# A change to a kernel

A Trainium2 kernel in raw Bass. Each change is traced through the code before it is run; then its result is given, and at the end why.

## The inputs

From the reference program:

~~~python
kernel_name = 'mk_decoder_preln_d1_seqx_r8_14fb7f'
~~~

The reference program's inputs, by name, type and shape:

~~~text
x: float32 [8, 128, 256]
ctx_2048: float32 [8, 128, 256]
mask_Bx1x2048_fk1: float32 [8, 1, 256]
L0_attn_w_qkv: float32 [768, 256]
L0_attn_w_out: float32 [256, 256]
L0_attn_w_c1: float32 [64, 256]
L0_attn_w_c2: float32 [1, 64]
L0_xattn_Wq: float32 [128, 128]
L0_xattn_bq: float32 [128]
L0_xattn_Wk: float32 [128, 128]
L0_xattn_bk: float32 [128]
L0_xattn_Wv: float32 [128, 128]
L0_xattn_bv: float32 [128]
L0_ffn_expert_bias: float32 [8]
L0_ffn_gate_w: float32 [8, 256]
L0_ffn_w1: float32 [8, 128, 256]
L0_ffn_w2: float32 [8, 256, 128]
L0_ffn_w3: float32 [8, 128, 256]
L0_ffn_sw1: float32 [128, 256]
L0_ffn_sw2: float32 [256, 128]
L0_ffn_sw3: float32 [128, 256]
~~~

## The kernel

This version passes the check below. Parts that the changes do not touch are left out, as marked.

~~~python
from contextlib import ExitStack
import concourse.bass as bass
from concourse import mybir
import numpy as np
F32 = mybir.dt.float32
BF16 = mybir.dt.bfloat16
ALU = mybir.AluOpType
ACT = mybir.ActivationFunctionType
AX = mybir.AxisListType
P = 128
B, D = 8, 256
PAIRS = B // 2
H = 16
HD1, HD2 = D // H, P // H
# ... lines 15 to 20 left out
SLOTS = 6
# ... lines 22 to 24 left out
MAX_ROW = SLOTS * HD1
A_ROWS, B_ROWS = MAX_ROW, MAX_ROW + 3
HALF, U = P // 2, H // 2
# ... lines 28 to 31 left out
UP0, UP1, MISC, DOWN = 4, 5, 6, 7
PV, SEL = UP0, UP1
KEY_BANK, VALUE_BANK = 2, 3
BOTH, FIRST, SECOND = slice(0, 2), slice(0, 1), slice(1, 2)
TURN0, TURN1 = PAIRS - 1, PAIRS
def columns(batches):
    return slice(P * batches.start, P * batches.stop)
# ... lines 39 to 41 left out
def banks_of(i, batches):
    if batches == FIRST:
        return Banks(1, (0, SEL), 1, None, 1)
    if batches == SECOND:
        return Banks(3, (3, MISC), 3, None, PV)
    if i == PAIRS - 2:
        return Banks(MISC, (MISC, SEL), MISC, DOWN, DOWN)
    return Banks(UP0, (UP0, UP1), UP0, DOWN, DOWN)
PAIR_BANKS = (0, 2, MISC)
SELF_BANKS = (DOWN, MISC)
# ... lines 52 to 66 left out
              ("max", 6, 2, ("max", 14)), ("exp", 4, 0, ("exp", 3)), ("max", 7, 2, ("max", 15)),
              ("exp", 5, 1, ("exp", 4)), ("turn", 0, 0, None), ("exp", 6, 0, ("exp", 5)), ("exp", 7, 1, ("exp", 6)))
FIRST_BANKS = (2, 3, 0, 7)
LEAD = ((0, 1), (2,), (3,), (), (4,), (5,), (6,), (), (7,))
ORDER = (E,) + tuple(range(E))
def wait(engine, sem, count):
    if count > 0:
        engine.wait_ge(sem, count)
def out_bank(j):
    return (1, SEL, MISC, MISC)[j]
def query_bank(c):
# ... lines 78 to 83 stand in the diff
    return (0, 2)[a] if i == PAIRS - 1 else SEL
def turn_bank(i, a):
    if i == PAIRS - 1:
        return (0, 2)[a]
    return (0, MISC)[a]
class Chain:
    def __init__(self, engine, sem, links):
        self.engine, self.sem, self.links = engine, sem, links
    def start(self, turn):
        self.base, self.n = turn * self.links, 0
    def link(self, instruction):
# ... lines 95 to 99 left out
def decoder(nc, x, ctx_in, mask, wqkv, wout, wq, wk, wv, bq, bk, bv, ebias, gate, w13, w2,
            cos, sin, keep_qk, keep_kq, ident, lower, out):
    with ExitStack() as stack:
        def sb(name, shape, dt=F32):
            return stack.enter_context(nc.sbuf_tensor(name, shape, dt))
        def sem(name):
            return stack.enter_context(nc.semaphore(name))
        ps = stack.enter_context(nc.psum_tensor("ps", [P, 8, 512], F32))
# ... lines 108 to 120 left out
        id_b = sb("id_b", [P, P], BF16)
# ... lines 122 to 138 left out
        stack1_own = [sb(f"stack1_{n}", [P, H, D], BF16) for n in "qk"]
        v1 = sb("v1", [P, 2, 2, H, 32])
        max1 = sb("max1", [P, 2, H])
        mrest1 = sb("mrest1", [P, 2, H])
        mparts1 = sb("mparts1", [P, 2, P], BF16)
        mT1 = sb("mT1", [3 * H, D], BF16)
# ... lines 145 to 155 left out
        stack1 = (stack1_own, stack1_second, stack1_own, stack1_own)
        v2t = sb("v2t", [P, 4, P])
        v2 = sb("v2", [P, 4, H, 32])
        max2 = sb("max2", [P, 2, 2, H])
        mrest2 = sb("mrest2", [P, 2, 2, H])
# ... lines 161 to 225 left out
        rope_done = sem("rope_done")
        v1_ready = sem("v1_ready")
        high1 = sem("high1")
        rest1_ready = sem("rest1_ready")
        mid1 = sem("mid1")
        parts1_ready = sem("parts1_ready")
        stack1_ld = sem("stack1_ld")
        scores_a1 = sem("scores_a1")
        max1_done = sem("max1_done")
        mp1_chain = sem("mp1_chain")
# ... lines 236 to 242 stand in the diff
        o1_sb = sem("o1_sb")
        owns = sem("owns")
        placed1 = sem("placed1")
        o1_inverse = sem("o1_inverse")
        attn_ready = sem("attn_ready")
        oproj = sem("oproj")
        x1_ready = sem("x1_ready")
        ln2_chain = sem("ln2_chain")
        xn2_ready = sem("xn2_ready")
        mbcs_ready = sem("mbcs_ready")
# ... lines 253 to 286 left out
        gates_ready = sem("gates_ready")
# ... lines 288 to 314 left out
        def _(sp):
# ... lines 316 to 326 left out
                sp.dma_start(w13_sb[:, first:last], w13[:, first:last]).then_inc(ld_experts, 16)
                sp.dma_start(w2_sb[:, first:last], w2[:, first:last]).then_inc(ld_experts, 16)
            def self_part(j, c):
                sp.wait_ge((high1, mid1, parts1_ready)[c], j)
                if c == 0 and j > 1:
                    sp.wait_ge(scores_b1, 8 * (1, 3)[j - 2])
                for n in range(2):
                    for slot in HOLDS[n][c]:
                        sp.dma_start(stack1[j][n][slot:MAX_ROW:STEP1], parts1[:, c, n, :]).then_inc(stack1_ld, 16)
            def first_part(n, c):
# ... lines 337 to 345 stand in the diff
                    sp.dma_start(stack2[i % 2][n][slot::STEP2].rearrange("r u a t -> r (u a t)"),
                                 parts2[:, c].rearrange("p a t -> p (a t)")).then_inc((q2_ld, k2_ld)[n][i % 2], 16)
            def cross_mask_rows(i):
                for n in range(2):
                    for s in range(2):
                        for a in range(2):
                            rows = d_mrow[n, 2 * i + a, s].rearrange("j (d o) t -> (j d) o t", o=1)
                            sp.dma_start(stack2[i % 2][n][MASK_SLOTS[s]::STEP2, :, a, :],
                                         rows.broadcast_to([2 * HD2, U, D])).then_inc(mask2_ld[i % 2], 16)
            def cross_max(i, a):
                sp.wait_ge(mT2_sb, 2 * i + a + 1)
                for half in range(2):
                    first = HALF * half + MAX_ROW2
                    sp.dma_start(stack2[i % 2][0][first:first + 2 * STEP2 + 1:STEP2, :, a, :],
                                 mT2[HALF * half:HALF * half + 3 * U, a, :]).then_inc(mrow2_ld[a], 16)
# ... lines 361 to 366 left out
            def gates_store(turn, batches=BOTH):
                cols = columns(batches)
                sp.wait_ge(gT_sb, turn + 1)
                sp.dma_start(d_gates[:, cols], gT[:, cols]).then_inc(g_st, 16)
            def gates_load(turn, batches=BOTH):
                cols = columns(batches)
                sp.wait_ge(g_st, 16 * (turn + 1))
                for q in range(E // 2):
                    rows = d_gates[2 * q:2 * q + 2, cols].rearrange("(o e) t -> o e t", o=1)
                    sp.dma_start(g_bc[:, 2 * q:2 * q + 2, cols],
                                 rows.broadcast_to([P, 2, cols.stop - cols.start])).then_inc(g_ld[q], 16)
            def mask_rows_store():
                sp.wait_ge(mrow_copies, 5)
                for n, rows in enumerate((mrow_q, mrow_k)):
                    for j in range(2):
                        sp.dma_start(d_mrow[n, :, :, j].rearrange("b s d t -> b s (d t)"),
                                     rows.rearrange("b (s d) t -> b s (d t)", s=2)).then_inc(mrow_st, 16)
            def body(i, has_experts, has_self, has_next):
                j, s, f = i + 1, i + 2, i - 1
                if has_next:
# ... lines 387 to 399 stand in the diff
                        cross_part(j, 1, c)
                if has_next:
                    sp.wait_ge(v2_proj, j + 1)
                    load_ctx(s)
                    if has_experts:
                        sp.wait_ge(x2_ready, 2 * f + 2)
                    load_masks(s)
                if s + 1 < PAIRS:
                    sp.wait_ge(x1_ready, j + 1)
                    load_x(s + 1)
                if has_self:
                    for c in range(3):
                        cross_part(j, 0, c)
                if has_experts:
# ... lines 414 to 420 stand in the diff
                cols = slice(D * n, D * (n + 1))
                sp.dma_start(wqkv_sb[:, :, cols], wqkv[:, cols].rearrange("(k p) n -> p k n", p=P)
                             ).then_inc(ld_qkv[n], 16)
            load_x(1)
            load_ctx(0)
            load_masks(0)
            first_part(0, 0)
            first_part(0, 1)
            first_part(1, 1)
            first_part(0, 2)
# ... lines 431 to 450 left out
            cross_max(0, 0)
            for c in range(3):
                self_part(2, c)
            cross_mask_rows(1)
            load_ctx(2)
            load_masks(2)
            sp.wait_ge(x1_ready, 2)
            load_x(3)
            cross_part(1, 0, 0)
            cross_max(0, 1)
# ... lines 461 to 467 stand in the diff
            cross_max(PAIRS - 1, 0)
            gates_store(PAIRS - 2)
            gates_load(PAIRS - 2)
            cross_max(PAIRS - 1, 1)
            store(PAIRS - 2)
            store_batch(TURN0, 0)
            store_batch(TURN1, 1)
            sp.wait_ge(out_st, 16 * (PAIRS + 1))
        @block.tensor
        def _(pe):
# ... lines 478 to 486 left out
            def self_project(j, n):
# ... lines 488 to 490 left out
                elif j == 1:
                    pe.wait_ge(rope_read, 1 + n)
                elif n == 1:
                    pe.wait_ge(v1_ready, j + 1)
                elif j == 2:
# ... lines 496 to 513 left out
            def self_max_scores(j, c):
                a, h0 = c // 4, 4 * (c % 4)
                if c == 0:
                    pe.wait_ge(stack1_ld, N_STACK1 * (j + 1))
                if j == 1 and c < 4:
                    if c == 0:
                        pe.wait_ge(qk2_done[1], 1)
                    elif c == 1:
                        pe.wait_ge(v2t_ready, 1)
                    elif c == 2:
                        pe.wait_ge(exp1, 8)
                    else:
                        pe.wait_ge(o1_sb, 2)
                elif j == 1:
# ... lines 528 to 533 stand in the diff
                pe.matmul(bank, id_b[:], keep_sb[:, 0].rearrange("p g s -> p (g s)"), start=True, stop=False,
                          skip_group_check=True)
                for n in range(4):
                    cols = slice(P * a, P * (a + 1))
                    mm = pe.matmul(bank[:, P * n:P * (n + 1)], stack1[j][0][0:A_ROWS, h0 + n, cols],
# ... lines 539 to 555 stand in the diff
                    pe.wait_ge(v1_ready, 1)
                elif c >= len(banks):
                    pe.wait_ge(exp1, 8 * j + c - len(banks) + 1)
                bank = ps[:, banks[c % len(banks)], :]
                pe.matmul(bank, id_b[:], keep_sb[:, 1].rearrange("p g s -> p (g s)"), start=True, stop=False,
                          skip_group_check=True)
                for n in range(4):
                    cols = slice(P * a, P * (a + 1))
                    mm = pe.matmul(bank[:, P * n:P * (n + 1)], stack1[j][1][0:B_ROWS, h0 + n, cols],
                                   stack1[j][0][0:B_ROWS, h0 + n, cols], start=False, stop=(n == 3),
                                   skip_group_check=True)
                mm.then_inc(scores_b1, 1)
            def self_values(j, c):
                a, g = c // 4, c % 4
                pe.wait_ge(exp1, 8 * j + c + 1)
                if c == 0:
                    pe.wait_ge(v1_ready, j + 1)
# ... lines 573 to 578 left out
            def self_place(j, a):
# ... lines 580 to 582 left out
                elif j == 0:
                    pe.wait_ge(rope_read, 3)
                elif j + 1 < PAIRS:
# ... lines 586 to 588 left out
                for q in range(2):
                    for parity in range(2):
                        mm = pe.matmul(ps[HALF * parity:HALF * (parity + 1), (SEL, MISC)[a], D * q:D * (q + 1)],
                                       own1[:, q], o1[:, parity::2, P * a:P * (a + 1)], start=True, stop=True)
                mm.then_inc(placed1, 1)
            def self_project_out(j):
                pe.wait_ge(attn_ready, 2 * j + 2)
                if j == 0:
                    pe.wait_ge(ld_wout, 16)
                    pe.wait_ge(v1_ready, 2)
# ... lines 599 to 611 left out
            def cross_project_values(c):
                if c == 1:
                    pe.wait_ge(max1_done, 16)
# ... lines 615 to 627 left out
            def cross_max_scores(i, a, u, pair, free=None):
# ... lines 629 to 645 left out
                elif i == 0 and a == 1 and u == 1:
                    pe.wait_ge(attn_ready, 4)
                    pe.wait_ge(o1_sb, 4)
                elif i == PAIRS - 1:
                    if a == 0 and u == 0:
                        pe.wait_ge(mT2_sb, 2 * i)
                    elif a == 0 and u > 5:
# ... lines 653 to 655 left out
                elif a == 0 and u < 2:
                    wait(pe, exp2, 16 * i - 1 + u if i else 0)
                elif a == 0 or u < 5:
# ... lines 659 to 661 left out
                for t in range(2):
                    for half in range(2):
                        rows = slice(HALF * half, HALF * (half + 1))
# ... lines 665 to 668 left out
            def cross_turn_max(i, a):
                pe.wait_ge(mparts2_ready, 2 * i + a + 1)
                mT = ps[:, turn_bank(i, a), :].bitcast(BF16)
                for t in range(2):
                    mm = pe.transpose(mT[:, P * t:P * (t + 1)], mparts2[:, a, t], id_b[:])
                mm.then_inc(mT2_ps, 1)
            def cross_exp_scores(i, a, u, pair, free=None):
# ... lines 676 to 680 left out
                elif i == PAIRS - 1:
                    if a == 0 and u == 0:
                        pe.wait_ge(mT2_sb, 2 * i + 1)
                    elif a == 0:
                        pe.wait_ge(exp2, 16 * i + u)
                    elif u == 0:
                        pe.wait_ge(mT2_sb, 2 * i + 2)
                    elif u == 3:
# ... lines 689 to 692 left out
                elif a == 1:
                    pe.wait_ge(exp2, 16 * i + U + max(u - 1, 0))
                elif u == 0 and i == 0:
                    pe.wait_ge(mT2_sb, 1)
                elif u == 0:
                    pe.wait_ge(max2_done, 16 * i + 11)
                elif u < 5 and u != 1:
                    pe.wait_ge(max2_done, 16 * i + (13, 14, 16)[u - 2])
                elif u > 4:
                    pe.wait_ge(exp2, 16 * i + u - 1)
                for t in range(2):
                    for half in range(2):
                        rows = slice(HALF * half, HALF * (half + 1))
# ... lines 706 to 709 left out
            def cross_values(i, a, g, t):
                if t == 0:
                    pe.wait_ge(exp2, 16 * i + U * a + 2 * g + 2)
                    if g == 0:
# ... lines 714 to 716 left out
                        elif i == 0:
                            pe.wait_ge(rope_read, 6)
                        elif i < PAIRS - 1:
# ... lines 720 to 731 left out
            def cross_place(i, a):
# ... lines 733 to 735 left out
                elif a == 1:
                    pe.wait_ge(exp2, 16 * PAIRS)
                elif i == PAIRS - 1:
                    pe.wait_ge(exp2, 16 * i + U)
                elif i == 0:
# ... lines 741 to 748 left out
            def experts_turn(i, batches=BOTH):
                bank, rows = banks_of(i, batches), range(batches.start, batches.stop)
                if batches == BOTH:
                    if i + 3 < PAIRS:
                        pe.wait_ge(rope_read, 2 * (i + 4))
                    elif i + 2 < PAIRS:
# ... lines 755 to 757 left out
                elif batches == FIRST:
# ... lines 759 to 777 left out
            def expert_up(i, n, batches=BOTH):
                e, u, cols = ORDER[n], 9 * i + n, columns(batches)
# ... lines 780 to 797 left out
                for w in range(2):
                    for k in range(KT):
                        mm = pe.matmul(ps[:, banks_of(i, batches).up[n % 2], D * w + cols.start:D * w + cols.stop],
                                       w13_sb[:, e, k, w, :], xn3T[:, k, cols], start=(k == 0), stop=(k == KT - 1))
                mm.then_inc(up, 1)
            def experts_gates(i, batches=BOTH):
                pe.wait_ge(gates_ready, i + 1)
                for a in range(batches.start, batches.stop):
                    mm = pe.transpose(ps[0:E, banks_of(i, batches).gates, D + P * a:D + P * (a + 1)], gates[:, a, :], id_f[:])
                mm.then_inc(g_ps, 1)
            def gates_spread(i, a):
                pe.wait_ge(gates_ready, i + 1)
# ... lines 810 to 823 left out
                    pe.wait_ge(gT_sb, i + 1)
                if n == 0 and batches == FIRST:
                    pe.wait_ge(spread_sb, 2)
                if n == 0 and batches == SECOND:
                    pe.wait_ge(o2_sb, 2 * PAIRS)
                for a in range(batches.start, batches.stop):
                    mm = pe.matmul(ps[:, banks_of(i, batches).down, D * a:D * (a + 1)], hT[:, n % 2, P * a:P * (a + 1)],
                                   w2_sb[:, e, :], start=(n == 0 and a == batches.start), stop=(n == E),
                                   skip_group_check=True)
                mm.then_inc(down, 1)
# ... lines 834 to 839 stand in the diff
                        self_max_scores(s, u)
                    if u >= 2:
                        cross_values(i, 1, (u - 2) // 2, u % 2)
                    if u == 2:
                        cross_place(i, 0)
                    if has_self and not has_next:
# ... lines 846 to 852 stand in the diff
                    if step == 0:
                        for u in LEAD[0]:
                            cross_max_scores(i, 0, u, u % 2)
                    if has_next and step == 0:
                        self_turn(s)
                    if has_experts and step == 0:
                        cross_place(f, 1)
                    if has_next and step == 0:
                        self_project_v(s)
                    if has_self and step < 8:
                        self_exp_scores(j, step, (MISC,))
# ... lines 864 to 868 left out
                    if has_next and step == 2:
                        self_project(s, 0)
                    if has_next and step == 4:
# ... lines 872 to 874 left out
                    if has_experts and step == 7:
                        experts_turn(f)
                    if has_experts and step == 8:
# ... lines 878 to 880 left out
                if has_experts:
                    expert_up(f, 0)
                    experts_gates(f)
                    expert_up(f, 1)
                for k in range(E + 2):
                    if has_experts and k + 2 <= E:
# ... lines 887 to 898 left out
                    if has_experts and k > 0:
                        expert_down(f, k - 1)
                for n, (kind, u, pair) in enumerate(JOBS):
                    if (kind, u) == ("exp", 1):
                        if has_self:
                            pe.wait_ge(qk2_done[0], j + 1)
                        if has_experts:
# ... lines 906 to 915 left out
                    cross_values(i, 0, 3, t)
                second_batch(i, has_self, has_next)
            pe.wait_ge(ld_ident, 16)
            self_turn(0)
            for n in range(2):
                self_project(0, n)
            self_project_v(0)
            self_turn(1)
            self_project_v(1)
            for n in range(2):
# ... lines 926 to 935 stand in the diff
                if step > 0:
                    self_values(0, step - 1)
                if step == 6:
                    self_place(0, 0)
            self_place(0, 1)
            for c in range(4):
                self_max_scores(1, c)
# ... lines 943 to 950 stand in the diff
            for step in range(9):
                if step < 8:
                    self_exp_scores(1, step, (MISC,))
                if step > 0:
                    self_values(1, step - 1)
                for u in FIRST_STEPS[step]:
                    cross_max_scores(0, 0, u, u % 2)
                if step == 1:
                    self_project_v(2)
                if step == 2:
# ... lines 961 to 967 left out
            for kind, u, pair, free in FIRST_JOBS:
# ... lines 969 to 972 left out
                elif kind == "max":
                    cross_max_scores(0, 1, u, pair, free)
                elif kind == "out":
                    self_project_out(1)
                elif kind == "query":
# ... lines 978 to 995 left out
            experts_gates(last - 1)
            expert_up(last - 1, 1)
            for k in range(E + 2):
                if k + 2 <= E:
                    expert_up(last - 1, k + 2)
                for kind, u in LAST_JOBS[k]:
                    if kind == "exp":
                        cross_exp_scores(last, 0, u, 0)
                    elif kind == "max":
# ... lines 1005 to 1049 left out
        def _(act):
            def self_tokens(j):
                act.wait_ge(xT1_ps, j + 1)
                wait(act, up, 9 * (j - 3))
                act.copy(xn1T[:].rearrange("p k s -> p (k s)"), ps[:, UP0, :]).then_inc(xT1_sb, 1)
            def self_values_copy(j):
# ... lines 1056 to 1059 left out
                act.copy(v1[:, j % 2, :, :, 0:HD1], ps[:, value_bank(j), :].rearrange("p (a h d) -> p a h d", a=2, h=H)
                         ).then_inc(v1_ready, 1)
            def first_high_part(n):
                act.wait_ge(rope_done, n + 1)
                act.copy(parts1[:, 0, n], qk1[:, n]).then_inc(first_high[n], 1)
            def first_mid_part(n):
                act.wait_ge(first_rest[n], 1)
                act.copy(parts1[:, 1, n], qk1[:, n]).then_inc(first_mid[n], 1)
            def self_high(j):
                act.wait_ge(rope_done, 2 * j + 2)
                act.wait_ge(stack1_ld, N_STACK1 * j)
                act.copy(parts1[:, 0], qk1[:]).then_inc(high1, 1)
# ... lines 1072 to 1083 stand in the diff
                act.activation(prob1[:, c % 2, :], ps[:, banks[c % len(banks)], :], ACT.Exp,
                               scale=float(HD1) ** -0.5).then_inc(exp1, 1)
            def self_out(j, a):
                act.wait_ge(values1, 8 * j + 4 * a + 4)
                wait(act, placed1, 2 * (j - 1) + a + 1)
                act.copy(o1[:, :, P * a:P * (a + 1)], ps[:, DOWN, :].rearrange("p (g s) -> p g s", g=4)
                         ).then_inc(o1_sb, 1)
            def turn_max(i, a):
                act.wait_ge(mT2_ps, 2 * i + a + 1)
                wait(act, mrow2_ld[a], 32 * i)
                act.copy(mT2[:, a, :], ps[:, turn_bank(i, a), :].bitcast(BF16)[:, 0:D]).then_inc(mT2_sb, 1)
# ... lines 1095 to 1101 left out
            def cross_out(i, a):
                act.wait_ge(values2, 8 * i + 4 * a + 4)
                wait(act, placed2, 2 * i + a)
                act.copy(o2[:].rearrange("p g s -> p (g s)"), ps[:, PV, :]).then_inc(o2_sb, 1)
            def cross_high(c, n):
# ... lines 1107 to 1111 left out
                act.copy(parts2[:, 0], qk2[:]).then_inc(high2[n], 1)
            def cross_mid(c, n):
                act.wait_ge(rest2_ready[n], c + 1)
                act.copy(parts2[:, 1], qk2[:]).then_inc(mid2[n], 1)
            def experts_tokens(i, batches=BOTH):
                cols = columns(batches)
                act.wait_ge(xT3_ps, i + 1)
                act.copy(xn3T[:, :, cols],
                         ps[:, banks_of(i, batches).turn, :].rearrange("p (k s) -> p k s", k=KT)[:, :, cols]
# ... lines 1121 to 1126 left out
            def tanh_up(i, n, batches=BOTH):
                cols = columns(batches)
                act.wait_ge(u_ready, 9 * i + n + 1)
                wait(act, h_ready, 9 * i + max(n - 1, 0))
                act.activation(tanh_u[:, n % 2, cols], u13[:, n % 2, 0, cols], ACT.Tanh, scale=0.5).then_inc(th_ready, 1)
            def spread(a):
                for q in range(2):
                    act.wait_ge(spread_ps, 2 * a + q + 1)
                    act.copy(g_bc[:, 4 * q:4 * q + 4, P * a:P * (a + 1)],
                             ps[:, SPREAD[a][q], :].rearrange("p (e s) -> p e s", e=4)).then_inc(spread_sb, 1)
            def experts_gates(i, batches=BOTH):
                cols = columns(batches)
                act.wait_ge(g_ps, i + 1)
# ... lines 1140 to 1148 stand in the diff
                    cross_out(f, 1)
                if has_next:
                    self_tokens(s)
                for c in range(8):
                    if has_self:
                        self_exponential(j, c, (MISC,))
                    if has_next and c == 2:
                        self_values_copy(s)
                    if has_self and c == 4:
                        self_out(j, 0)
                if has_experts:
                    experts_tokens(f)
                if has_self:
                    self_out(j, 1)
                if has_next:
# ... lines 1164 to 1173 stand in the diff
                    if k == 0:
                        turn_max(i, 0)
                    if has_self and k == 2:
                        cross_high(j, 1)
                    if has_self and k == 3:
                        cross_mid(j, 1)
                    if has_self and k == 6:
                        cross_high(j, 0)
                    if has_self and k == 7:
                        cross_mid(j, 0)
# ... lines 1184 to 1189 left out
                second_batch(i, has_next)
# ... lines 1191 to 1202 left out
            self_tokens(1)
            first_high_part(1)
            for n in range(2):
                first_mid_part(n)
            act.wait_ge(first_high[1], 1)
            for slot in HOLDS[1][0]:
                act.dma_start(stack1[0][1][slot:MAX_ROW:STEP1], parts1[:, 0, 1, :]).then_inc(stack1_ld, 16)
            for j in range(2):
                self_values_copy(j)
            act.dma_start(ebias_sb[:], ebias.broadcast_to([P, E])).then_inc(ld_gate, 16)
# ... lines 1213 to 1221 stand in the diff
                    cross_high(0, 1)
                if c == 3:
                    cross_mid(0, 1)
                if c == 4:
                    self_out(0, 0)
            self_out(0, 1)
            act.wait_ge(mrow_chain, 10)
            for r in (2, 3):
                act.copy(mrow_q[:, 3 * r:3 * r + 3, :], mrow_q[:, 3:6, :]).then_inc(mrow_copies, 1)
# ... lines 1231 to 1240 stand in the diff
                if c == 1:
                    cross_high(1, 1)
                if c == 2:
                    self_values_copy(2)
                if c == 3:
                    cross_mid(1, 1)
                if c == 4:
                    self_out(1, 0)
            self_out(1, 1)
            self_high(2)
            turn_max(0, 0)
            self_mid(2)
            for kind, u, pair, free in FIRST_JOBS:
# ... lines 1254 to 1259 left out
                elif kind == "turn":
# ... lines 1261 to 1271 left out
            experts_gates(last - 1)
# ... lines 1273 to 1301 left out
        def _(pool):
# ... lines 1303 to 1312 left out
            def cross_mask_values(c):
                pool.wait_ge(v2t_ready, c + 1)
                wait(pool, values2, 8 * c)
                for n in range(4):
                    keep = m_col[:, c % 3, n // 2, n % 2:n % 2 + 1].rearrange("p (o u) -> p o u", o=1)
                    ins = nc.gpsimd.tensor_tensor(v2[:, n, :, 0:HD2], v2t[:, n, :].rearrange("p (h d) -> p h d", h=H),
                                                  keep.broadcast_to([P, H, HD2]), ALU.mult)
# ... lines 1320 to 1325 left out
            def expert_product(i, n, batches=BOTH):
                u, cols = 9 * i + n, columns(batches)
                pool.wait_ge(u_ready, u + 1)
                wait(pool, h_ready, 9 * i + max(n - 1, 0))
                nc.gpsimd.tensor_tensor(u_times_u3[:, n % 2, cols], u13[:, n % 2, 0, cols], u13[:, n % 2, 1, cols], ALU.mult
# ... lines 1331 to 1335 left out
            def self_low(j):
                pool.wait_ge(mid1, j)
                pool.wait_ge(rest1_ready, j)
                nc.gpsimd.tensor_tensor(parts1[:, 2], qk1[:], parts1[:, 1], ALU.subtract).then_inc(parts1_ready, 1)
# ... lines 1340 to 1342 left out
            def cross_low(c, n):
                pool.wait_ge(mid2[n], c + 1)
                pool.wait_ge(rest2_ready[n], c + 1)
                nc.gpsimd.tensor_tensor(parts2[:, 2], qk2[:], parts2[:, 1], ALU.subtract).then_inc(parts2_ready[n], 1)
            def body(i, has_experts, has_self, has_next):
                j, s, f = i + 1, i + 2, i - 1
                cross_mask_values(i)
                if has_self:
                    cross_mask_scale(j)
                if has_experts:
# ... lines 1353 to 1363 stand in the diff
                        cross_low(j, 1)
                    if has_self and k == 4:
                        inverse_deviation(1, j)
                    if has_self and k == 7:
                        cross_rest(j, 0)
                    if has_self and k == 8:
                        cross_low(j, 0)
                if s + 1 < PAIRS:
                    inverse_deviation(0, s + 1)
            pool.wait_ge(small_fills, 1)
# ... lines 1374 to 1377 left out
            nc.gpsimd.memset(mparts1[:], 0.0).then_inc(fill_mparts1, 1)
# ... lines 1379 to 1383 left out
            ones = stack1[0][1][MAX_ROW:P].rearrange("r h t -> r (h t)").bitcast(F32)
# ... lines 1385 to 1395 left out
            ones = stack1[1][1][MAX_ROW:P].rearrange("r h t -> r (h t)").bitcast(F32)
# ... lines 1397 to 1437 left out
        def _(dve):
# ... lines 1439 to 1474 left out
            mp1 = Chain(dve, mp1_chain, 3)
            mp2 = Chain(dve, mp2_chain, 3)
            def max_parts(chain, turn, top, rest, part, ready):
                chain.start(turn)
                chain.link(v.tensor_scalar(part[0], top, -1.0, None, ALU.mult))
                chain.link(v.scalar_tensor_tensor(rest, top, -1.0, part[0], ALU.mult, ALU.subtract))
                chain.link(v.tensor_copy(part[1], rest))
                v.tensor_tensor(part[2], rest, part[1], ALU.subtract).then_inc(ready, 1)
                chain.end()
# ... lines 1484 to 1494 left out
                                ps[:, (UP1, UP0)[n], :].rearrange("p (g s) -> p g s", g=4),
                                cos_sb[:].rearrange("p (o s) -> p o s", o=1).broadcast_to([P, 4, P]), ALU.mult)
                v.stream_shuffle(swapped[:, n, :], ps[:, (UP1, UP0)[n], :], [lane ^ U for lane in range(32)]
                                 ).then_inc(rope_read, 1)
            def self_rope_sum(j, n):
                dve.wait_ge(rope_read, 2 * j + n + 1)
                dve.wait_ge(sin_done, 2 * j + n + 1)
                v.tensor_tensor(qk1[:, n, :], qk1[:, n, :], swapped[:, n, :], ALU.add).then_inc(rope_done, 1)
            def self_max(j, c):
                a, h0 = c // 4, 4 * (c % 4)
# ... lines 1505 to 1516 stand in the diff
                dve.wait_ge(placed1, 2 * j + a + 1)
                wait(dve, attn_ready, 2 * j + a)
                v.reciprocal(o1s[:], own[:, 1]).then_inc(o1_inverse, 1)
                dve.wait_ge(o1_inverse, 2 * j + a + 1)
                v.tensor_tensor(attnT[:, :, cols], own[:, 0], o1s[:], ALU.mult).then_inc(attn_ready, 1)
            def self_residual(j):
                dve.wait_ge(oproj, j + 1)
                wait(dve, out_st, 16 * (j - 2))
                v.tensor_tensor(xr[:, j % 3].rearrange("p a d -> p (a d)"), ps[:, out_bank(j), :],
                                x_in[:, j % 2].rearrange("p a d -> p (a d)"), ALU.add).then_inc(x1_ready, 1)
# ... lines 1527 to 1554 left out
            def cross_max(i, a, u, pair):
                bank = PAIR_BANKS[pair]
                dve.wait_ge(scores_a2, 16 * i + U * a + u + 1)
                v.tensor_reduce(max2[:, a].rearrange("p t (j u) -> p j t u", j=2)[:, :, :, u],
                                ps[:, bank:bank + 2, :].rearrange("p j (t s) -> p j t s", t=2), AX.X, ALU.max
                                ).then_inc(max2_done, 1)
            def cross_max_parts(i, a):
# ... lines 1562 to 1564 left out
                parts = mparts2[:, a].rearrange("p t (j r) -> p (t j) r", j=2)
                max_parts(mp2, 2 * i + a, max2[:, a].rearrange("p t (j u) -> p (t j) u", j=2),
                          mrest2[:, a].rearrange("p t (j u) -> p (t j) u", j=2),
                          [parts[:, :, U * c:U * (c + 1)] for c in range(3)], mparts2_ready)
# ... lines 1569 to 1589 left out
            def read_up(i, n, batches=BOTH):
                cols = columns(batches)
# ... lines 1592 to 1594 left out
                src = ps[:, banks_of(i, batches).up[n % 2], :].rearrange("p (w t) -> p w t", w=2)[:, :, cols]
                if ORDER[n] == E:
                    ins = v.tensor_copy(u13[:, n % 2, :, cols], src)
                else:
# ... lines 1599 to 1602 left out
                    gate_row = g_bc[:, ORDER[n]:ORDER[n] + 1, cols]
                    ins = v.tensor_tensor(u13[:, n % 2, :, cols], src,
                                          gate_row.broadcast_to([P, 2, cols.stop - cols.start]), ALU.mult)
                ins.then_inc(u_ready, 1)
            def hidden(i, n, batches=BOTH):
                cols = columns(batches)
# ... lines 1609 to 1611 left out
                v.scalar_tensor_tensor(hT[:, n % 2, cols], tanh_u[:, n % 2, cols], 1.0, u_times_u3[:, n % 2, cols],
                                       ALU.add, ALU.mult).then_inc(h_ready, 1)
            def experts_route(i, batches=BOTH):
# ... lines 1615 to 1633 left out
                v.scalar_tensor_tensor(gates[:, b], rank[:, b], 2.0, score[:, b], ALU.is_lt, ALU.mult
                                       ).then_inc(gates_ready, 1)
                route.end()
            def experts_finish(i, batches=BOTH):
                p = (PAIRS - 1 if batches == SECOND else i) % 3
                dve.wait_ge(down, 9 * (i + 1))
                v.scalar_tensor_tensor(xr[:, p, batches], ps[:, banks_of(i, batches).down, :]
                                       .rearrange("p (a d) -> p a d", a=2)[:, batches], 0.5,
                                       xr[:, p, batches], ALU.mult, ALU.add).then_inc(x3_ready, 1)
            def second_batch(i, has_self, has_next):
                j, s = i + 1, i + 2
# ... lines 1645 to 1653 stand in the diff
                cross_out(i, 0)
                if has_self and not has_next:
                    for u in range(4, 6):
                        cross_max(j, 0, u, 2)
            def body(i, has_experts, has_self, has_next):
                j, s, f = i + 1, i + 2, i - 1
                for u in range(2):
                    cross_max(i, 0, u, u % 2)
                if has_experts:
                    cross_out(f, 1)
                    experts_norm(f)
                for u in range(2, 6):
                    cross_max(i, 0, u, u % 2)
                    if has_next and u in (2, 3):
                        self_rope(s, u - 2)
                    if has_next and u == 4:
# ... lines 1670 to 1673 left out
                cross_max(i, 0, 6, 0)
                if has_experts:
                    experts_route(f)
                cross_max(i, 0, 7, 1)
                cross_max_parts(i, 0)
                if has_experts:
# ... lines 1680 to 1682 left out
                for k in range(E + 1):
                    if has_experts and k < E:
# ... lines 1685 to 1694 left out
                    if has_experts:
                        hidden(f, k)
                    if 3 < k < 8:
                        cross_max(i, 1, k - 4, k % 2)
                if has_experts:
                    experts_finish(f)
                for kind, u, pair in JOBS:
                    if kind == "max":
                        cross_max(i, 1, u, pair)
                cross_max_parts(i, 1)
                second_batch(i, has_self, has_next)
# ... lines 1706 to 1712 left out
            v.tensor_copy(id_b[:], id_f[:]).then_inc(consts, 1)
# ... lines 1714 to 1716 left out
            dve.wait_ge(ld_tables, 32)
            for n in range(2):
                self_rope(0, n)
            for n in range(2):
                self_rope_sum(0, n)
            first_rest_part(dve, v, 1)
            first_low_part(dve, v, 1)
            for n in range(2):
                self_rope(1, n)
            for c in range(8):
# ... lines 1727 to 1733 stand in the diff
            for a in range(2):
                self_normalise(0, a)
            for c in range(4):
# ... lines 1737 to 1747 stand in the diff
            for u in range(8):
                cross_max(0, 0, u, u % 2)
                if u in (1, 3):
                    self_rope(2, u // 2)
                if u in (4, 5):
                    self_rope_sum(2, u - 4)
                if u == 5:
                    self_normalise(1, 0)
            cross_max_parts(0, 0)
            self_normalise(1, 1)
            for kind, u, pair, free in FIRST_JOBS:
                if kind == "max":
                    cross_max(0, 1, u, pair)
# ... lines 1761 to 1773 left out
            for u in (6, 7):
                cross_max(last, 0, u, u - 6)
            cross_max_parts(last, 0)
            experts_route(last - 1)
            cross_max(last, 1, 0, 1)
            read_up(last - 1, 0)
            for k in range(E + 1):
                if 0 < k < E:
                    read_up(last - 1, k + 1)
                for kind, u in LAST_JOBS[k]:
                    if kind == "max":
                        cross_max(last, 1, u, 1)
# ... lines 1786 to 1819 left out
    return cos, sin, keep, np.ascontiguousarray(keep.T), np.eye(P, dtype=np.float32), lower
# ... lines 1821 to 1853 left out
~~~

## The check

Each version is built for the chip and then run in the instruction-level simulator with its race detector on. The run must end, and the outputs must be finite and agree with the reference within bounds. A version can fail by a data race, a semaphore race, a deadlock, NaN or inf, wrong values, a read of memory that it has not written, or a refusal by the build. The simulator fills memory that was never written with NaN and refuses most reads of bytes that still belong to an earlier tile. The race detector takes semaphore waits and drains, with what follows from them, as order. Queue order serves between TensorE's matmuls and transposes, except in the row-tile case below; on another engine it does not order a compute instruction's write after an earlier compute instruction's read, whatever the distance. It also counts as data races, when nothing orders them, two engines on one PSUM bank and 32-partition quadrant, reads included; two matmuls from different row tiles of one tiling mode into one bank and quadrant; and two Pool instructions in which different Q7 cores both read or both write the same 16 partitions, the cores being counted from each operand's start partition. A wait on an engine's compute instruction covers its earlier compute instructions. Most reads of SBUF or PSUM bytes last written under another tensor's name are refused, padding included.

## Change 1, to the kernel above

~~~diff
--- before.py
+++ after.py
@@ -78,6 +78,8 @@
     return (1, SEL, MISC, MISC)[c]
 def self_bank(j, c):
     return FIRST_BANKS[c % 4] if j == 1 else SELF_BANKS[c % 2]
+def row_bank(j, a):
+    return 1 if j == 0 and a == 0 else MISC
 def value_bank(j):
     return (0, 1, UP0, UP0)[j]
 def place_bank(i, a):
@@ -236,7 +238,7 @@
         mparts1_ready = sem("mparts1_ready")
         mT1_ps = sem("mT1_ps")
         mT1_sb = sem("mT1_sb")
-        mrow1_ld = sem("mrow1_ld")
+        mrow1_ld = [sem(f"mrow1_ld{a}") for a in range(2)]
         scores_b1 = sem("scores_b1")
         exp1 = sem("exp1")
         values1 = sem("values1")
@@ -337,9 +339,10 @@
                 sp.wait_ge((first_high, first_mid, first_low)[c][n], 1)
                 for slot in HOLDS[n][c]:
                     sp.dma_start(stack1[0][n][slot:MAX_ROW:STEP1], parts1[:, c, n, :]).then_inc(stack1_ld, 16)
-            def self_max(j):
-                sp.wait_ge(mT1_sb, j + 1)
-                sp.dma_start(stack1[j][0][MAX_ROW:B_ROWS], mT1[:]).then_inc(mrow1_ld, 16)
+            def self_max(j, a):
+                cols = slice(P * a, P * (a + 1))
+                sp.wait_ge(mT1_sb, 2 * j + a + 1)
+                sp.dma_start(stack1[j][0][MAX_ROW:B_ROWS, :, cols], mT1[:, cols]).then_inc(mrow1_ld[a], 16)
             def cross_part(i, n, c):
                 sp.wait_ge((high2, mid2, parts2_ready)[c][n], i + 1)
                 for slot in HOLDS[n][c]:
@@ -387,13 +390,12 @@
                     self_part(s, 0)
                 if has_experts:
                     gates_store(f)
+                if has_experts:
+                    gates_load(f)
+                cross_max(i, 0)
                 if has_next:
                     self_part(s, 1)
-                if has_experts:
-                    gates_load(f)
-                if has_next:
                     self_part(s, 2)
-                cross_max(i, 0)
                 if has_self:
                     cross_mask_rows(j)
                     for c in range(3):
@@ -414,7 +416,8 @@
                     store(f)
                 cross_max(i, 1)
                 if has_next:
-                    self_max(s)
+                    for a in range(2):
+                        self_max(s, a)
             load_x(0)
             sp.dma_start(id_f[:], ident).then_inc(ld_ident, 16)
             for n in range(3):
@@ -461,7 +464,8 @@
             for c in (1, 2):
                 cross_part(1, 0, c)
             load_experts(6, 9)
-            self_max(2)
+            for a in range(2):
+                self_max(2, a)
             for i in range(1, PAIRS - 2):
                 body(i, True, True, True)
             body(PAIRS - 2, True, True, False)
@@ -528,6 +532,8 @@
                     pe.wait_ge(max1_done, 8 + c - 3)
                 elif c == 1 and j > 1:
                     pe.wait_ge(mT2_sb, 2 * (j - 1))
+                elif c == 5 and j > 1:
+                    pe.wait_ge(mT1_sb, 2 * j + 1)
                 elif c > 1:
                     pe.wait_ge(max1_done, 8 * j + c - 1)
                 bank = ps[:, self_bank(j, c), :]
@@ -539,17 +545,18 @@
                                    stack1[j][1][0:A_ROWS, h0 + n, cols], start=False, stop=(n == 3),
                                    skip_group_check=True)
                 mm.then_inc(scores_a1, 1)
-            def self_turn_max(j):
-                pe.wait_ge(mparts1_ready, j + 1)
-                mT = ps[:, MISC, :].bitcast(BF16)
-                for a in range(2):
-                    mm = pe.transpose(mT[:, P * a:P * (a + 1)], mparts1[:, a], id_b[:])
-                mm.then_inc(mT1_ps, 1)
+            def self_turn_max(j, a):
+                pe.wait_ge(mparts1_ready, 2 * j + a + 1)
+                if j == 0 and a == 0:
+                    pe.wait_ge(v1_ready, 2)
+                mT = ps[:, row_bank(j, a), :].bitcast(BF16)
+                pe.transpose(mT[:, P * a:P * (a + 1)], mparts1[:, a], id_b[:]).then_inc(mT1_ps, 1)
             def self_exp_scores(j, c, banks):
                 a, h0 = c // 4, 4 * (c % 4)
+                if c % 4 == 0:
+                    pe.wait_ge(mrow1_ld[a], 16 * (j + 1))
                 if c == 0:
-                    pe.wait_ge(mrow1_ld, 16 * (j + 1))
-                    pe.wait_ge(mT1_sb, j + 1)
+                    pe.wait_ge(mT1_sb, 2 * j + 2)
                     if j < 2:
                         pe.wait_ge(fill_ones[j], 1)
                 elif c == 1 and j == 0:
@@ -834,6 +841,8 @@
             def second_batch(i, has_self, has_next):
                 j, s = i + 1, i + 2
                 for u in range(U + 2):
+                    if has_next and u == 5:
+                        self_turn_max(s, 0)
                     if u < U:
                         cross_exp_scores(i, 1, u, u % 2)
                     if has_next and u < 8:
@@ -846,7 +855,7 @@
                         for n in EARLY[u]:
                             cross_max_scores(j, 0, n, 2)
                 if has_next:
-                    self_turn_max(s)
+                    self_turn_max(s, 1)
             def body(i, has_experts, has_self, has_next):
                 j, s, f = i + 1, i + 2, i - 1
                 for step in range(9):
@@ -926,10 +935,12 @@
                 self_project(1, n)
             pe.wait_ge(consts, 2)
             for c in range(8):
+                if c == 6:
+                    self_turn_max(0, 0)
                 self_max_scores(0, c)
             cross_project_keys(0)
             cross_project_values(0)
-            self_turn_max(0)
+            self_turn_max(0, 1)
             for step in range(9):
                 if step < 8:
                     self_exp_scores(0, step, (MISC, 0))
@@ -943,8 +954,9 @@
             self_project_out(0)
             for c in range(4, 8):
                 self_max_scores(1, c)
+            self_turn_max(1, 0)
             cross_project(0)
-            self_turn_max(1)
+            self_turn_max(1, 1)
             cross_project_keys(1)
             cross_project_values(1)
             self_turn(2)
@@ -1072,12 +1084,14 @@
             def self_mid(j):
                 act.wait_ge(rest1_ready, j)
                 act.copy(parts1[:, 1], qk1[:]).then_inc(mid1, 1)
-            def self_max_row(j):
-                act.wait_ge(mT1_sb, j + 1)
-                act.dma_start(stack1[j][0][MAX_ROW:B_ROWS], mT1[:]).then_inc(mrow1_ld, 16)
-            def self_turn_max(j):
-                act.wait_ge(mT1_ps, j + 1)
-                act.copy(mT1[:], ps[0:3 * H, MISC, :].bitcast(BF16)[:, 0:D]).then_inc(mT1_sb, 1)
+            def self_max_row(j, a):
+                cols = slice(P * a, P * (a + 1))
+                act.wait_ge(mT1_sb, 2 * j + a + 1)
+                act.dma_start(stack1[j][0][MAX_ROW:B_ROWS, :, cols], mT1[:, cols]).then_inc(mrow1_ld[a], 16)
+            def self_turn_max(j, a):
+                cols = slice(P * a, P * (a + 1))
+                act.wait_ge(mT1_ps, 2 * j + a + 1)
+                act.copy(mT1[:, cols], ps[0:3 * H, row_bank(j, a), :].bitcast(BF16)[:, cols]).then_inc(mT1_sb, 1)
             def self_exponential(j, c, banks):
                 act.wait_ge(scores_b1, 8 * j + c + 1)
                 wait(act, values1, 8 * j + c - 1)
@@ -1140,9 +1154,11 @@
                 act.copy(gT[:, cols], ps[0:E, banks_of(i, batches).gates, D + cols.start:D + cols.stop]).then_inc(gT_sb, 1)
             def second_batch(i, has_next):
                 for u in range(U):
+                    if has_next and u == 5:
+                        self_turn_max(i + 2, 0)
                     exponential(i, 1, u, u % 2)
                 if has_next:
-                    self_turn_max(i + 2)
+                    self_turn_max(i + 2, 1)
             def body(i, has_experts, has_self, has_next):
                 j, s, f = i + 1, i + 2, i - 1
                 if has_experts:
@@ -1164,10 +1180,10 @@
                     self_high(s)
                 if has_experts:
                     experts_logits(f)
+                if has_experts:
+                    experts_gates(f)
                 if has_next:
                     self_mid(s)
-                if has_experts:
-                    experts_gates(f)
                 for k in range(E + 1):
                     if has_experts:
                         tanh_up(f, k)
@@ -1213,9 +1229,11 @@
             act.dma_start(gate_sb[:], gate.rearrange("(k p) n -> p k n", p=P)).then_inc(ld_gate, 16)
             act.dma_start(lower_sb[:].rearrange("p e f -> p (e f)"), lower.broadcast_to([P, E * E])).then_inc(ld_gate, 16)
             self_high(1)
+            self_turn_max(0, 0)
+            self_max_row(0, 0)
             self_mid(1)
-            self_turn_max(0)
-            self_max_row(0)
+            self_turn_max(0, 1)
+            self_max_row(0, 1)
             for c in range(8):
                 self_exponential(0, c, (MISC, 0))
                 if c == 1:
@@ -1231,10 +1249,12 @@
             for c in range(3):
                 src = mrow_q[:, c:c + 1, :]
                 act.copy(mrow_k[:, 3 + 3 * c:6 + 3 * c, :], src.broadcast_to([B, 3, D])).then_inc(mrow_copies, 1)
+            self_turn_max(1, 0)
+            self_max_row(1, 0)
             cross_high(0, 0)
             cross_mid(0, 0)
-            self_turn_max(1)
-            self_max_row(1)
+            self_turn_max(1, 1)
+            self_max_row(1, 1)
             self_tokens(2)
             for c in range(8):
                 self_exponential(1, c, (MISC,))
@@ -1353,11 +1373,14 @@
                     inverse_deviation(2, f)
                 if has_next:
                     self_sine(s)
+                    if has_experts:
+                        pool.wait_ge(gates_ready, f + 1)
                     self_rest(s)
-                    self_low(s)
                 for k in range(E + 1):
                     if has_experts:
                         expert_product(f, k)
+                    if has_next and k == 1:
+                        self_low(s)
                     if has_self and k == 2:
                         cross_rest(j, 1)
                     if has_self and k == 3:
@@ -1505,12 +1528,12 @@
                 dve.wait_ge(scores_a1, 8 * j + c + 1)
                 v.tensor_reduce(max1[:, a, h0:h0 + 4], ps[:, self_bank(j, c), :].rearrange("p (g s) -> p g s", g=4),
                                 AX.X, ALU.max).then_inc(max1_done, 1)
-            def self_max_parts(j):
-                dve.wait_ge(max1_done, 8 * (j + 1))
-                if j == 0:
+            def self_max_parts(j, a):
+                dve.wait_ge(max1_done, 8 * j + 4 * (a + 1))
+                if j == 0 and a == 0:
                     dve.wait_ge(fill_mparts1, 1)
-                parts = mparts1[:, :, 0:3 * H].rearrange("p t (c h) -> p t c h", c=3)
-                max_parts(mp1, j, max1[:], mrest1[:], [parts[:, :, c] for c in range(3)], mparts1_ready)
+                max_parts(mp1, 2 * j + a, max1[:, a], mrest1[:, a],
+                          [mparts1[:, a, H * c:H * (c + 1)] for c in range(3)], mparts1_ready)
             def self_normalise(j, a):
                 cols = slice(P * a, P * (a + 1))
                 own = ps[:, (SEL, MISC)[a], :].rearrange("p (q c s) -> p q c s", q=2, c=KT)
@@ -1645,9 +1668,10 @@
                 if s + 1 < PAIRS:
                     self_norm(s + 1)
                 if has_next:
-                    for c in range(8):
-                        self_max(s, c)
-                    self_max_parts(s)
+                    for a in range(2):
+                        for c in range(4):
+                            self_max(s, 4 * a + c)
+                        self_max_parts(s, a)
                 if has_self and not has_next:
                     for u in range(4):
                         cross_max(j, 0, u, 2)
@@ -1727,7 +1751,8 @@
                 self_max(0, c)
                 if c in (1, 2):
                     self_rope_sum(1, c - 1)
-            self_max_parts(0)
+                if c % 4 == 3:
+                    self_max_parts(0, c // 4)
             cross_key_bias(0)
             cross_value_bias(0)
             mask_rows()
@@ -1737,11 +1762,12 @@
                 self_max(1, c)
             self_residual(0)
             cross_norm(0)
+            self_max_parts(1, 0)
             for c in range(4, 7):
                 self_max(1, c)
             cross_query_bias(0)
             self_max(1, 7)
-            self_max_parts(1)
+            self_max_parts(1, 1)
             self_norm(2)
             cross_key_bias(1)
             cross_value_bias(1)
~~~

### Trace

1. Hunks in order.
- `row_bank(j, a)`: bank 1 for (0,0), otherwise MISC (6).
- `mrow1_ld` becomes two semaphores, one per `a`.
- SP `self_max(j, a)` sends half the columns of `mT1` to rows 96:99 of `stack1[j][0]`.
- SP body: `gates_load` and `cross_max(i, 0)` move ahead of `self_part(s, 1)` and `self_part(s, 2)`. The `self_max` calls run twice.
- PE: `self_max_scores` at c=5, j>1 waits on `mT1_sb`. `self_turn_max` is split in two, `self_exp_scores` waits change, and the call sites move.
- ACT: the row copies and sends are split, and `self_mid(s)` goes after `experts_gates(f)`.
- Pool: a `gates_ready` wait precedes `self_rest`, and `self_low` moves to k=1.
- DVE: `self_max_parts(j, a)`, with its call sites.

2. Counts. `mparts1_ready`, `mT1_ps` and `mT1_sb` now rise twice per j. Readers ask for `2 * j + a + 1`, and `self_exp_scores` asks for `2 * j + 2`. For j=3 these are 7 and 8. DVE waits `8 * j + 4 * (a + 1)`: 4, 8 for j=0 and 28, 32 for j=3. The chain takes turn `2 * j + a` with three links, as `mp2` already does with `2 * i + a`. The counts agree.

3. Operands. `max1[:, a]` and `mrest1[:, a]` are [128,16], and `mparts1[:, a, 16c:16c+16]` is [128,16], so the shapes match. The DMA destination is [3,16,128], its source [48,128]: 6144 elements each, with partitions stepping only in dim 0. A bf16 transpose fills columns 128a to 128a+127. That is an even, unit-step run starting on a 4-byte boundary, which satisfies the pair rule that the Trainium skill states for narrow transposes into PSUM.

4. Who writes `mparts1` columns 48:128 before PE transposes all 128? The Pool memset covers both halves. DVE waits `fill_mparts1` at (0,0), and (0,1) follows that wait in DVE order. PE reaches the bytes through `mparts1_ready`.

5. Can DVE overwrite `mparts1`, `mrest1` or `max1` too early on the next j? DVE's first `self_max(j+1, ...)` waits on a `scores_a1` from a PE instruction after both transposes of j. Those transposes waited on the last `max_parts` operation. That closes the write-after-read for both halves.

6. Can ACT overwrite `mT1[:, cols]` while the previous DMA reads it? PE waits `mrow1_ld[0]` at c=0 and `mrow1_ld[1]` at c=4 of `self_exp_scores(j)`. It transposes (j+1, a) only later, and ACT waits for that transpose. Within one j the column ranges are disjoint. Each semaphore has one DMA in flight, so no other increment can meet its wait.

7. Is half a row enough for `self_exp_scores`? Both operands use `cols = P*a:P*(a+1)` with a = c // 4, so c=0..3 read only half 0. Half 1 is waited for at c=4. The maximum scores read `0:A_ROWS`, rows 0:96, so the early DMA into rows 96:99 does not meet them.

8. Bank 1 for (0,0). `value_bank(1)` is 1, and `v1_ready >= 2` means that ACT has read it. Scores of j=0 use banks 7 and 6. `self_project_out(0)` writes bank 1 later, after PE waited `mT1_sb >= 2`, so the row copy is over. For (0,1) in MISC, `mparts1_ready >= 2` covers the maximum of c=7.

9. Steady MISC. Scores c=1, 3, 5, 7 use MISC. The transpose (s,0) sits before c=5; its `mparts1_ready` implies maxima 0..3, hence c=3 has been read. Score c=5 then waits `2 * j + 1`, so ACT's copy is complete, and that chain includes the old guard on c=3. Score c=7 waits `8 * j + 6`, so c=5 has been read. Transpose (s,1) waits for all eight. No two engines are left in that bank.

10. Could u=5 form a cycle? PE issues scores 0..4 and `cross_exp_scores` 0..4 first; DVE needs scores 0..3 only. ACT has issued exponentials 0..4 before waiting for the transpose. PE's `cross_values` at u=4 asks for 16i+8+4, exponentials 0..3. No cycle is present.

11. Prologue j=0. At c=6 PE waits on DVE maxima 0..3 and `v1_ready`, and ACT made both value copies earlier. ACT's `self_high(1)` needs `rope_done` 4, from DVE at c=1 and c=2, before `self_max_parts(0, 0)`. This order proceeds.

12. Prologue j=1. PE runs out-projection 0, scores 4..7, transpose (1,0), then `cross_project(0)`. DVE runs residual, `cross_norm(0)`, `self_max_parts(1, 0)`, maxima 4..6, `cross_query_bias(0)`. Score 7 waits only 12, which is maxima 0..3 of j=1. ACT places the row copy before `cross_high(0, 0)`, matching PE. MISC was last read by `self_normalise(0, 1)`, earlier in DVE order than `mparts1_ready` 3. Would `cross_norm(0)` wait on something inside `cross_project(0)`, or would that function write MISC? Their bodies are left out. The printed `query_bank(0)` is 1, not MISC, and the printed lines show no such wait.

13. Body reordering. Pool waits `gates_ready` f+1 and then does `self_rest`; DVE's route comes after logits, which ACT issues before its `self_mid`. `self_mid` waits for `self_rest` only. `self_low` after product 1 needs `mid1`. Products 0 and 1 need `read_up`, and product 1's gates come from `gates_load`, now ahead of both self parts on SP. SP's `cross_max(i, 0)` needs ACT `turn_max` at k=0, after `tanh_up(f, 0)`, with no dependence on `self_part(s, 1)`. ACT's `cross_high(j, 0)` at k=6 may follow SP's `cross_part(j, 1)`, which follows `self_part(s, 2)` fed at Pool k=1. The chain runs forward.

14. Forecast. No fault follows from the printed lines. The riskiest new access is the transpose of half 0 into MISC between scores 3 and 5; `pe.wait_ge(mT1_sb, 2 * j + 1)` closes it. The remaining doubt is a deadlock through the unprinted bodies of step 12. A pass is expected.

Verdict before the run: it passes the check (chance of passing: 80 in 100).

### Result

The version failed with a data race.

~~~text
PsumBankConflict: PSUM bank conflict (core 0): PE WRITE(ps) and the earlier Activation READ(ps) both use PSUM bank 6, partitions 0-31, and nothing orders them: the earlier instruction is Activation instruction #49 and engine PE is only synchronized with Activation instructions through #43.
Prior Instruction I-2680 : ACT TensorCopy wait:S[mT1_ps]>=3 out=[dt.bfloat16@mT1_set:[[256, 48], [1, 128]]] in=[dt.bfloat16@ps_set+6144:[[8192, 48], [1, 128]]]  update:S[mT1_sb]++1
Current Instruction I-600 :  PE Matmult wait:S[mparts1_ready]>=4 out=[dt.bfloat16@ps_set+6272:[[8192, 128], [1, 128]]] in=[dt.bfloat16@id_b_set:[[128, 128], [1, 128]], dt.bfloat16@mparts1_set+128:[[256, 128], [1, 128]]] start_tensor_calc=True stop_tensor_calc=True is_transpose=True tile_size=(128, 128) tile_position=(0, 0)  update:S[mT1_ps]++1
~~~

## Trying a fix

The message names PE I-600, the transpose at `mparts1` offset 128 that waits `mparts1_ready` for 4: `self_turn_max(1, 1)`. The earlier access is ACT I-2680, the copy of half 0 on `mT1_ps` 3. Both are in bank 6, since `row_bank` gives MISC to (1,0) and (1,1). Disjoint columns do not help. Count 4 covers only the maxima and their parts; DVE never waits for ACT's copy. PE knows ACT through #43 and the copy is #49. Step 9's wait for `2 * j + 1` stands at c=5 with j>1, and scores 4..7 of j=1 precede transpose (1,0). The new prologue line `self_turn_max(1, 1)` thus has no such guard. The repair can make PE wait `mT1_sb` 3 before it. Pair 0 uses banks 1 and 6, and later pairs have the c=5 wait, so only pair 1 needs it.

~~~diff
--- before.py
+++ after.py
@@ -550,4 +550,6 @@
                 if j == 0 and a == 0:
                     pe.wait_ge(v1_ready, 2)
+                elif j == 1 and a == 1:
+                    pe.wait_ge(mT1_sb, 2 * j + 1)
                 mT = ps[:, row_bank(j, a), :].bitcast(BF16)
                 pe.transpose(mT[:, P * a:P * (a + 1)], mparts1[:, a], id_b[:]).then_inc(mT1_ps, 1)
~~~

`mT1_sb` reaches 3 exactly when ACT's copy of (1,0) ends, so the second transpose follows that read of bank 6. ACT issues this copy before `cross_high(0, 0)` and `self_turn_max(1, 1)`, and its printed waits need nothing from transpose (1,1), so no cycle is seen. The remaining risk is a wait in left-out code, or a second fault in the reordered body that the first one hid. A pass is likely. Chance of passing: 85 in 100.

The patched version passed the check.

The pass confirms that ordering transpose (1,1) after the `mT1_sb` count of 3 cures the fault and closes no cycle; the patched version was not run on a chip. It gives up the overlap of that transpose with ACT's copy of half 0. "DVE never waits for ACT's copy" is too wide: it holds up to count 4, but `self_normalise(1, a)` later waits `placed1`, behind PE's `mT1_sb` wait. A different bank in `row_bank` was not tried.

## Why change 1 failed

The deciding rule stands in the check and on the Trainium skill's PSUM page: two engines may not touch one bank and quadrant at once, even at disjoint columns. Before the change, both transposes preceded one `mT1_ps` increment, so the single copy read the bank after both writes. A chip would be harmed if they overlapped: `PSUM_COLLISION` and mostly wrong data in the read (not run).

The trace in hindsight. Step 12 went wrong. It says "MISC was last read by `self_normalise(0, 1)`", which fits only the first transpose. Before transpose (1,1), the newest reader of MISC is ACT's own copy of half 0, and the step never asked what orders the two. It asked instead whether `cross_norm(0)` waits on something inside `cross_project(0)` and whether that function writes MISC.

Step 9 had found the needed kind of ordering for the steady case, but its result was not tested at j=1. Step 14 then named that guard as closing the riskiest access, without its condition `j > 1`. Its claim that no fault follows from the printed lines, with only a deadlock left in doubt, was wrong.

The printed code showed the gap: `row_bank(1, 0)` and `row_bank(1, 1)` are both MISC, and `self_turn_max` for j=1 waits only on `mparts1_ready`. The body of `cross_project` is left out, but no printed line supplied the order.

To carry over. When one PSUM write and its copy-out are split into two halves in the same bank, and their quadrants overlap, check for every turn that something orders the second write and the first half's copy, and read the condition on any guard that is meant to do it (here `j > 1`).
